# A change to a kernel

A Trainium2 kernel in raw Bass. Each change is traced through the code before it is run; then its result is given, and at the end why.

## The inputs

The reference program's inputs, by name, type and shape:

~~~text
x: float32 [16, 100, 128]
ctx_1024: float32 [16, 1444, 128]
mask_BxSxS2_ik0: int32 [16, 100, 1444]
mask_Bx1x1xS2_ik0: int32 [16, 1, 1, 1444]
L0_xattn_W: float32 [128, 128]
L0_xattn_b: float32 [128]
L0_ffn_routers: float32 [4, 128, 16]
L0_ffn_W1: float32 [16, 128, 512]
L0_ffn_W2: float32 [16, 512, 128]
L1_xattn_wq: float32 [128, 128]
L1_xattn_bq: float32 [128]
L1_xattn_wk: float32 [128, 128]
L1_xattn_bk: float32 [128]
L1_xattn_wv: float32 [128, 128]
L1_xattn_bv: float32 [128]
L1_xattn_wo: float32 [128, 128]
L1_xattn_bo: float32 [128]
L1_ffn_W_r: float32 [128, 128]
L1_ffn_W_k: float32 [128, 128]
L1_ffn_W_v: float32 [128, 128]
L1_ffn_mu_r: float32 [128]
L1_ffn_mu_k: float32 [128]
L2_xattn_wq: float32 [128, 128]
L2_xattn_bq: float32 [128]
L2_xattn_wk: float32 [128, 128]
L2_xattn_bk: float32 [128]
L2_xattn_wv: float32 [128, 128]
L2_xattn_bv: float32 [128]
L2_xattn_wo: float32 [128, 128]
L2_xattn_bo: float32 [128]
L2_ffn_router_w: float32 [128, 64]
L2_ffn_router_b: float32 [64]
L2_ffn_w1: float32 [64, 128, 32]
L2_ffn_b1: float32 [64, 32]
L2_ffn_w2: float32 [64, 32, 128]
L2_ffn_b2: float32 [64, 128]
L2_ffn_sw1: float32 [2, 128, 256]
L2_ffn_sb1: float32 [2, 256]
L2_ffn_sw2: float32 [2, 256, 128]
L2_ffn_sb2: float32 [2, 128]
L3_xattn_Wq: float32 [128, 128]
L3_xattn_bq: float32 [128]
L3_xattn_Wkv: float32 [128, 256]
L3_xattn_bkv: float32 [256]
L3_xattn_Wproj: float32 [128, 128]
L3_xattn_bproj: float32 [128]
L3_xattn_gq: float32 [8]
L3_xattn_gk: float32 [8]
L3_ffn_Wg: float32 [128, 8]
L3_ffn_W1: float32 [8, 128, 512]
L3_ffn_b1: float32 [8, 512]
L3_ffn_W2: float32 [8, 512, 128]
L3_ffn_b2: float32 [8, 128]
~~~

## The kernel

This version passes the check below. Parts that the changes do not touch are left out, as marked.

~~~python
from contextlib import ExitStack
# ... lines 2 to 7 stand in the diff
X = mybir.AxisListType.X
B, SQ, D = 16, 100, 128
SK = 1444
NT = B * SQ
KT = (SK + 127) // 128
KLAST = SK - 128 * (KT - 1)
H, HD = 16, 8
GH = 4
GROUPS = H // GH
GQ = GH * SQ
HALF = 2 * GQ
SLOTS = 2 * KT
TG = 4
BG = B // TG
NTG = NT // TG
E0, FF, L0 = 16, 512, 4
FC = FF // 128
E2, H2, K2 = 64, 32, 8
# ... lines 26 to 32 left out
KCHUNKS = [(0, 512), (512, 512), (1024, SK - 1024)]
SAFE = 60.0
def rows(t):
    return 128 if t < KT - 1 else KLAST
class Chain:
    def __init__(self, eng, sem, per=0):
        self.eng, self.sem, self.per, self.base, self.n = eng, sem, per, 0, 0
    def begin(self, b):
        assert self.n in (0, self.per), (self.n, self.per)
        self.base, self.n = b * self.per, 0
    def done(self, ins):
        ins.then_inc(self.sem, 1)
        self.n += 1
        self.eng.wait_ge(self.sem, self.base + self.n)
class Scope:
# ... lines 48 to 58 left out
    def sb(self, name, shape, dtype=F32):
        return self.stack.enter_context(self.nc.sbuf_tensor(f"{self.tag}_{name}", shape, dtype))
    def ps(self, name, shape):
        return self.stack.enter_context(self.nc.psum_tensor(f"{self.tag}_{name}", shape, F32))
    def sem(self, name):
        self.taken.append(self.nc.alloc_semaphore(f"{self.tag}_{name}"))
        return self.taken[-1]
    def sems(self, names):
        return [self.sem(n) for n in names.split()]
    def block(self):
        return self.stack.enter_context(self.nc.Block())
def setup(nc, k, ins):
    with Scope(nc, "setup") as c:
        x_in, filled, cut, made = c.sems("x_in filled cut made")
        block = c.block()
        @block.sync
        def _(sp):
            sp.dma_start(k.x[:, :, :], ins["x"].rearrange("b q d -> q b d")).then_inc(x_in, 16)
            sp.wait_ge(x_in, 16)
        @block.gpsimd
# ... lines 79 to 102 stand in the diff
            select(k.ident[:, :], [[-1, 128]], 0, 1, ALU.not_equal, 1.0)
# ... lines 104 to 110 stand in the diff
            dve.wait_ge(made, 1)
            ch = Chain(dve, made)
            ch.n = 1
            ch.done(dve.tensor_reduce(k.groupmask[:, :], k.headmask[:, :].rearrange("p (g j) -> p j g", j=GH), X, ALU.add))
            ch.done(dve.tensor_scalar(k.negident[:, :], k.ident[0:H, 0:H], -1.0, None, ALU.mult))
def layernorm(nc, k, tag):
    with Scope(nc, tag) as c:
# ... lines 118 to 121 left out
        step, var_ready, std_ready, xn_ready, turned_ready, copied = c.sems("step var std xn turned copied")
        block = c.block()
        @block.vector
        def _(dve):
# ... lines 126 to 132 left out
            dve.tensor_scalar(var[:, :], spread[:, :], 1.0 / D, 1e-5, ALU.mult, ALU.add).then_inc(var_ready, 1)
            dve.wait_ge(std_ready, 1)
            ch.done(dve.reciprocal(inv[:, :], std[:, :]))
            for g in range(TG):
                s = slice(g * BG, (g + 1) * BG)
                dve.tensor_tensor(square[:, s, :], centred[:, s, :],
                                  inv[:, s].unsqueeze(2).to_broadcast([SQ, BG, D]), ALU.mult).then_inc(xn_ready, 1)
# ... lines 140 to 153 left out
def l0_attention(nc, k, ins):
    with Scope(nc, "l0a") as c:
        qT = c.sb("qT", [128, B, SQ])
        w = c.sb("w", [128, D])
        bias = c.sb("b", [128, 1])
# ... lines 159 to 164 left out
        probs = c.sb("probs", [SQ, 2, SK])
# ... lines 166 to 170 left out
        py = c.ps("py", [128, 2, 512])
        w_in, q_made, q_kept = c.sems("w_in q_made q_kept")
        ctxT_in = c.sems("ctxT_in0 ctxT_in1")
        ctx_in = c.sems("ctx_in0 ctx_in1")
        mask_in = c.sems("mask_in0 mask_in1")
        q1_ready, scored, masked, maxed, exped, turned, kept, outed, added, step = c.sems(
# ... lines 177 to 179 left out
        def _(sp):
            sp.dma_start(w[:, :], ins["L0_xattn_W"]).then_inc(w_in, 16)
            sp.dma_start(bias[:, :], ins["L0_xattn_b"]).then_inc(w_in, 16)
            def load(b, j, again):
                if again:
                    sp.wait_ge(scored, b - 1)
                sp.dma_start(ctxT[:, j, :], ins["ctxT"][b]).then_inc(ctxT_in[j], 16)
                if again:
                    sp.wait_ge(masked, b - 1)
                sp.dma_start(mask[:, j, :], ins["mask_BxSxS2_ik0"][b]).then_inc(mask_in[j], 16)
                if again:
                    sp.wait_ge(outed, b + 1)
                n = 128 * (KT - 1)
                sp.dma_start(ctxN[:, j, 0:KT - 1, :],
                             ins["ctx_1024"][b][0:n, :].rearrange("(t p) d -> p t d", p=128)).then_inc(ctx_in[j], 16)
                sp.dma_start(ctxN[0:KLAST, j, KT - 1, :], ins["ctx_1024"][b][n:SK, :]).then_inc(ctx_in[j], 16)
# ... lines 196 to 268 left out
        def _(dve):
# ... lines 270 to 276 left out
            base = c.sem("dve_step")
            def maxes(b, h, j):
                dve.tensor_copy(q1[:, j, :], qT[:, b, :]).then_inc(q1_ready, 1)
                dve.wait_ge(mask_in[j], 16 * h + 16)
                dve.tensor_scalar(dropped[:, j, :], mask[:, j, :], -1.0, 1.0, ALU.mult, ALU.add).then_inc(masked, 1)
                dve.wait_ge(masked, b + 1)
                dve.wait_ge(scored, b + 1)
                dve.scalar_tensor_tensor(logits[:, j, :], dropped[:, j, :], NEG, ps[0:SQ, j, 0:SK],
                                         ALU.mult, ALU.add).then_inc(base, 1)
                dve.wait_ge(base, b + 1)
                dve.tensor_reduce(negmax[:, j:j + 1], logits[:, j, :], X, ALU.max, negate=True).then_inc(maxed, 1)
            def adds(b, j):
                dve.wait_ge(exped, b + 1)
                dve.reciprocal(inv[:, j:j + 1], total[:, j:j + 1]).then_inc(inv_ready, 1)
                dve.wait_ge(outed, b + 3)
                dve.wait_ge(inv_ready, b + 1)
                dve.scalar_tensor_tensor(k.x[:, b, :], py[0:SQ, j, 0:D], inv[:, j:j + 1], k.x[:, b, :],
                                         ALU.mult, ALU.add).then_inc(added, 1)
            inv_ready = c.sem("inv_ready")
# ... lines 296 to 300 left out
                adds(2 * i + 1, 1)
            maxes(B - 1, B // 2 - 1, 1)
            adds(B - 2, 0)
            adds(B - 1, 1)
def heads_attention(nc, k, ins, layer):
    masked, normed = layer == 2, layer == 3
    with Scope(nc, f"a{layer}") as c:
# ... lines 308 to 337 stand in the diff
            ksq = c.sb("ksq", [128, 512])
            klog = c.sb("klog", [128, 512])
            kinv = c.sb("kinv", [128, 512])
        score = c.ps("score", [128, 6 * 512])
# ... lines 342 to 375 stand in the diff
            batch(0, 0, 0)
            with eng.Fori(0, (B - 2) // 2) as i:
                batch(2 * i + 1, 1, i + 1)
# ... lines 379 to 386 stand in the diff
            if t == 1 and pooled and not (isinstance(b, int) and b < 1):
                eng.wait_ge(misc_full, use(b - 1, "sums") + 1 if not isinstance(b, int) or b > 1 else PRE)
            eng.wait_ge(exped, b * SLOTS + n + 1 + CR_S)
            if t > 1:
                eng.wait_ge(done, b * (KT - 1) + CR_A + t - 1)
            old = probs[0:r, (n - 2) % NP, :] if t == 1 else sums[0:r, j, hf, :]
            eng.tensor_tensor(sums[0:r, j, hf, :], old, probs[0:r, n % NP, :], ALU.add).then_inc(done, 1)
        @block.sync
        def _(sp):
            for n, name in enumerate(("wq", "wk", "wv", "wo")):
                sp.dma_start(w[:, n, :], ins[f"{name}{layer}"]).then_inc(w_in, 16)
            names = ["bq", "bk", "bv"] + (["gq", "gk"] if normed else [])
            for n, name in enumerate(names):
                sp.dma_start(cols[:, n:n + 1], ins[f"{name}{layer}"]).then_inc(cols_in, 16)
            sp.dma_start(bo[:, :], ins[f"bo{layer}"].partition_broadcast(SQ)).then_inc(cols_in, 16)
            if masked:
                sp.dma_start(maskcol[:, :, :], ins["keymask_cols"]).then_inc(cols_in, 16)
            def load(b, j, free_at=None):
# ... lines 405 to 421 stand in the diff
            for g in range(TG):
                pe.matmul(score[:, g * 512:g * 512 + NTG], w[:, 0, :], k.xnT[:, g * NTG:(g + 1) * NTG],
                          start=True, stop=True).then_inc(q_full, 1)
            if normed:
# ... lines 426 to 432 stand in the diff
                if name[0] == "K":
                    if n == 0:
                        pe.wait_ge(ctx_in[j], 16 * hh + 16)
                    a, m = KCHUNKS[n]
                    last = pe.matmul(misc[:, 0:m], w[:, 1, :], ctxT[:, j, a:a + m], start=True, stop=True)
                elif name[0] == "N":
                    a, m = KCHUNKS[n]
                    pe.wait_ge(ksq_ready, pb * 3 + n + 1)
# ... lines 441 to 445 left out
                else:
                    pe.wait_ge(prod_ready, pb + 1)
                    last = pe.matmul(misc[0:1, 0:H], kmax[:, j, 1:2], k.headmask[:, :], start=True, stop=True)
                last.then_inc(misc_full, 1)
            def mix(b, m, j):
                t, hf = m // 2, m % 2
                if m == 0:
                    pe.wait_ge(v_ready, 4 * b + 4)
                    pe.wait_ge(numer_free, b + 1)
                pe.wait_ge(exped, b * SLOTS + m + 1 + CR_S)
                if t == KT - 1:
                    pe.sem_inc(parted, 1)
                for gg in range(2):
                    g = 2 * hf + gg
                    last = pe.matmul(numer[32 * g:32 * g + 32, 0:GQ], v[0:rows(t), j, t, 32 * g:32 * g + 32],
                                     probs[0:rows(t), m % NP, gg * GQ:(gg + 1) * GQ],
                                     start=(t == 0), stop=(t == KT - 1))
                last.then_inc(mixed, 1)
            def maxima(b, j):
                pe.wait_ge(exped, b * SLOTS + CR_S)
                for h in range(H):
# ... lines 467 to 474 stand in the diff
                pe.transpose(misc[0:H, 0:SQ], rowmax[:, :], k.ident[0:SQ, 0:SQ]).then_inc(misc_full, 1)
                pe.wait_ge(shift_ready, b + 1)
            def body(b, j, hh, shifted):
                if not (isinstance(b, int) and b == B):
                    if shifted:
                        maxima(b, j)
                    else:
                        pe.sem_inc(max_full, H)
                        pe.sem_inc(misc_full, 1)
                for n in range(SLOTS):
                    end = isinstance(b, int) and b == B
                    if end and n > Y:
                        break
                    if not end:
                        t, hf = n // 2, n % 2
# ... lines 490 to 500 stand in the diff
                            if s == n and hh is not None:
                                piece(b, name, 1 - j, b + 1, hh)
                    if not (isinstance(b, int) and b == 0):
                        if n == SUMS:
# ... lines 505 to 519 stand in the diff
                    if n >= 2 and not end:
                        mix(b, n - 2, j)
            def batch(b, j, hh):
                if isinstance(b, int) and b == B:
# ... lines 524 to 531 stand in the diff
                    body(b, j, hh, True)
                with pe.Else():
# ... lines 534 to 539 stand in the diff
            act.sem_inc(exped, CR_S)
            act.wait_ge(cols_in, COLS)
            steps = Chain(act, a_step)
# ... lines 543 to 551 stand in the diff
                n = int(name[-1])
# ... lines 553 to 571 stand in the diff
                    act.activation(klog[:, 0:m], misc[:, 0:m], ACT.Ln, bias=eps[:, 0:1]).then_inc(misc_free, 1)
                    act.wait_ge(misc_free, use(b, name) + 2)
                    act.wait_ge(kinv_used, 3 * pb + n + 1)
                    act.activation(kinv[:, 0:m], klog[:, 0:m], ACT.Exp, scale=-0.5).then_inc(kinv_ready, 1)
            def batch(b, j, hh):
                if isinstance(b, int) and b == B:
                    return
                for n in range(SLOTS):
                    t, hf = n // 2, n % 2
                    r = rows(t)
                    if masked and n == 0:
# ... lines 583 to 590 stand in the diff
                    for name, s in at.items():
                        if s == n and hh is not None and name != "bound":
                            evacuate(b, name, 1 - j, b + 1)
            for name in prep:
                if name != "bound":
                    evacuate(-1, name, 0, 0)
            whole(act, batch)
        @block.gpsimd
        def _(pool):
            pool.sem_inc(summed_p, CR_A)
# ... lines 601 to 609 stand in the diff
                for n in range(1, SLOTS, 2):
                    if n >= 3:
# ... lines 612 to 618 stand in the diff
        def _(dve):
            dve.sem_inc(summed_v, CR_A)
            dve.sem_inc(mixed, CR_M)
            dve.sem_inc(misc_free, 1)
            dve.sem_inc(numer_free, 1)
            dve.sem_inc(max_free, 2)
            if normed:
                dve.sem_inc(kinv_used, 1)
            steps = Chain(dve, v_step)
            if normed:
                steps.done(dve.memset(eps[:, :], 1e-6))
            dve.wait_ge(cols_in, COLS)
            if masked:
                steps.done(dve.tensor_scalar(droppedcol[:, :, :], maskcol[:, :, :], 0, NEG * HSCALE, ALU.is_equal, ALU.mult))
            for g in range(TG):
                dve.wait_ge(q_full, g + 1)
                steps.done(dve.tensor_scalar(qT[:, g * BG:(g + 1) * BG, :],
# ... lines 636 to 680 stand in the diff
                        dve.wait_ge(mixed, b * SLOTS + CR_M)
                    full = [t for t in range(4 * n, 4 * n + 4) if rows(t) == 128]
                    dve.tensor_copy(v[:, j, full[0]:full[-1] + 1, :],
                                    misc[:, 0:128 * len(full)].rearrange("p (t d) -> p t d", d=D)).then_inc(v_ready, 1)
                    if len(full) < 4:
                        dve.tensor_copy(v[0:KLAST, j, KT - 1, :], misc[0:KLAST, 384:384 + D]).then_inc(v_ready, 1)
# ... lines 687 to 694 stand in the diff
                    step(dve.tensor_reduce(bound[:, j:j + 1], misc[0:1, 0:H], X, ALU.max))
                    dve.sem_inc(misc_free, 1)
                    step(dve.tensor_scalar(bound[:, j:j + 1], bound[:, j:j + 1], SAFE / HSCALE, -1.0, ALU.is_lt, ALU.mult))
                    dve.tensor_scalar(unsafe[:, j:j + 1], bound[:, j:j + 1], 1.0, None, ALU.add).then_inc(flag_ready, 1)
            prep_steps = Chain(dve, v_step)
            prep_steps.n = steps.n
            step = prep_steps.done
            for name in prep:
                piece(-1, name, 0, 0, 0)
            def finish(b, j, n):
                if n == 1:
                    dve.wait_ge(mixed, b * SLOTS + CR_M)
                    dve.tensor_tensor(own[:, :, :], numer[:, 0:GQ].rearrange("p (j q) -> p j q", j=GH),
                                      k.groupmask[:, :].unsqueeze(2).to_broadcast([128, GH, SQ]),
                                      ALU.mult).then_inc(numer_free, 1)
                    dve.wait_ge(numer_free, b + 1)
# ... lines 711 to 720 stand in the diff
                    dve.sem_inc(misc_free, 1)
            def maxima(b, j):
                if not (isinstance(b, int) and b == 0):
                    dve.wait_ge(scored, b * SLOTS)
                if masked:
# ... lines 726 to 737 stand in the diff
                        dve.wait_ge(max_free, b * H + h + 3)
                dve.wait_ge(misc_full, use(b, "max") + 1)
                dve.tensor_tensor(shift[:, :, :], misc[0:H, 0:SQ].unsqueeze(1).to_broadcast([H, H, SQ]),
                                  k.negident[:, :].unsqueeze(2).to_broadcast([H, H, SQ]), ALU.mult).then_inc(shift_ready, 1)
                dve.wait_ge(shift_ready, b + 1)
                dve.sem_inc(misc_free, 1)
            MSTEPS = 2 + H
            m_step = c.sem("m_step")
            def batch(b, j, hh):
                nonlocal step
                end = isinstance(b, int) and b == B
                if not end:
                    dve.wait_ge(flag_ready, b + 1)
                    dve.sem_inc(parted, 1)
# ... lines 752 to 754 left out
                    with dve.Else():
                        if masked:
                            dve.sem_inc(m_step, MSTEPS)
                        dve.sem_inc(max_free, H)
                        dve.sem_inc(shift_ready, 1)
                        dve.sem_inc(misc_free, 1)
                fin.n = 0
                fin.base = b * fin.per
                step = fin.done
                for n in range(SLOTS):
                    if not end and n % 2 == 0 and n >= 2:
                        add(dve, summed_v, b, n, j, False)
# ... lines 767 to 773 stand in the diff
                        if s == n and hh is not None:
                            piece(b, name, 1 - j, b + 1, hh)
                if isinstance(b, int) and b == B - 1:
                    while fin.n < fin.per:
                        dve.sem_inc(f_step, 1)
                        fin.n += 1
            whole(dve, batch)
def softmax_rows(dve, act_done, ch, logits, top, e, total, inv, probs, exp_ready, exped, E):
    wide = lambda a: a.unsqueeze(2).to_broadcast([SQ, B, E])
    ch.done(dve.tensor_reduce(top[:, :], logits[:, :, :], X, ALU.max))
    dve.tensor_tensor(e[:, :, :], logits[:, :, :], wide(top[:, :]), ALU.subtract).then_inc(exp_ready, 1)
# ... lines 785 to 797 left out
def l1_ffn(nc, k, ins):
    with Scope(nc, "f1") as c:
# ... lines 800 to 806 left out
        part = c.sb("part", [SQ, B, D])
        ps = c.ps("ps", [128, TG, 512])
        pv = c.ps("pv", [128, TG, 512])
        w_in, k_full, relued, squared, r_full, gated, v_full, step = c.sems(
# ... lines 811 to 868 left out
def l2_ffn(nc, k, ins):
    with Scope(nc, "f2") as c:
# ... lines 871 to 877 left out
        logits, e, probs, left, chosen, weights = (
# ... lines 879 to 882 left out
        own = c.sb("own", [E2, 2, BG, SQ])
# ... lines 884 to 887 left out
        py = c.ps("py", [128, 2, 512])
# ... lines 889 to 959 left out
        def _(pe):
# ... lines 961 to 974 left out
            def group(g):
# ... lines 976 to 989 left out
                for j in range(BG):
                    to = py[0:SQ, 0, j * D:(j + 1) * D]
# ... lines 992 to 999 left out
def dense_block(nc, k, ins, tag, layer, E, func, gates, acc, biased):
    with Scope(nc, tag) as c:
# ... lines 1002 to 1004 left out
        own = c.sb("own", [SQ, 2, B])
        hidden = c.sb("hidden", [128, 2, FC, NTG])
        ph = c.ps("ph", [128, 4, 512])
        py = c.ps("py", [128, 2, 512])
        w_in = c.sems("w_in0 w_in1")
        h_full, h_ready, y_full, y_added, own_ready, step = c.sems(
# ... lines 1011 to 1014 left out
        def _(sp):
            def load(e, j, again=True):
                if again:
                    sp.wait_ge(y_full, TG * e - TG + 2)
                sp.dma_start(w1[:, j, :], ins[f"L{layer}_W1"][e]).then_inc(w_in[j], 16)
                sp.dma_start(w2[:, j, :, :], ins[f"L{layer}_W2"][e].rearrange("(c p) d -> p c d", p=128)).then_inc(w_in[j], 16)
                if biased:
                    sp.dma_start(b1[:, j, :], ins[f"L{layer}_b1"][e]).then_inc(w_in[j], 16)
# ... lines 1023 to 1029 left out
        def _(pe):
# ... lines 1031 to 1038 left out
            def down(e, j, g, prev=0):
# ... lines 1040 to 1042 left out
                gg = (g - prev) % TG
# ... lines 1044 to 1064 left out
        def _(act):
            act.sem_inc(h_ready, FC)
            def ups(e, i, j):
                if biased:
                    act.wait_ge(w_in[j], W_IN * i + W_IN)
                for g in range(TG):
                    s = TG * e + g
                    act.wait_ge(y_full, s + 1)
                    for ci in range(FC):
                        act.wait_ge(h_full, FC * s + ci + 1)
                        act.activation(hidden[:, g % 2, ci, :], ph[:, ci, 0:NTG], func,
                                       bias=(b1[:, j, ci:ci + 1] if biased else 0.0)).then_inc(h_ready, 1)
# ... lines 1077 to 1098 left out
def l0_ffn(nc, k, ins):
    with Scope(nc, "f0") as o:
# ... lines 1101 to 1103 left out
        for layer in range(L0):
            with Scope(nc, f"f0r{layer}") as c:
                logits, e, probs, hit, onehot = (c.sb(n, [SQ, B, E0]) for n in "logits e probs hit onehot".split())
                top, total, inv = (c.sb(n, [SQ, B]) for n in "top total inv".split())
                ps = c.ps("ps", [128, 512])
                r_in, routed, exp_ready, exped, step = c.sems("r_in routed exp_ready exped step")
# ... lines 1110 to 1157 left out
def l3_ffn(nc, k, ins):
    with Scope(nc, "f3") as o:
        gates = o.sb("gates", [SQ, B, E3])
        with Scope(nc, "f3r") as c:
            wg = c.sb("wg", [128, E3])
            b2 = c.sb("b2", [E3, D])
            logits, e, probs, hit, one1, one2, rest, pos, before, keep, left = (
# ... lines 1165 to 1172 left out
            r_in, routed, exp_ready, exped, ones_ready, counted, gated, turned, turned_in, b2_full, step, s_step = c.sems(
# ... lines 1174 to 1209 left out
            def _(dve):
# ... lines 1211 to 1246 left out
                dve.tensor_tensor(gates[:, :, :], before[:, :, :], left[:, :, :], ALU.add).then_inc(gated, 1)
# ... lines 1248 to 1252 left out
def store(nc, k, out):
    with Scope(nc, "store") as c:
        (stored,) = c.sems("stored")
# ... lines 1256 to 1261 left out
    pass
def program(nc, ins, out, stages=8):
    k = Shared()
    with Scope(nc, "k") as c:
        k.x = c.sb("x", [SQ, B, D])
        k.xnT = c.sb("xnT", [128, NT])
        k.ident = c.sb("ident", [128, 128])
# ... lines 1269 to 1275 stand in the diff
        k.ones = c.sb("ones", [128, 128])
        k.backwards = c.sb("backwards", [128, E2])
        k.best = c.sb("best", [SQ, B])
        setup(nc, k, ins)
        steps = [
            lambda: l0_attention(nc, k, ins),
            lambda: l0_ffn(nc, k, ins),
# ... lines 1283 to 1341 left out
    ins = {n: nc.dram_tensor(f"in_{n}", a.shape, mybir.dt.from_np(a.dtype), kind="ExternalInput").ap()
           for n, a in arrays.items()}
# ... lines 1344 to 1347 left out
~~~

## The check

Each version is built for the chip and then run in the instruction-level simulator with its race detector on. The run must end, and the outputs must be finite and agree with the reference within bounds. A version can fail by a data race, a semaphore race, a deadlock, NaN or inf, wrong values, a read of memory that it has not written, or a refusal by the build. The simulator fills memory that was never written with NaN and refuses most reads of bytes that still belong to an earlier tile. The race detector takes semaphore waits and drains, with what follows from them, as order. Queue order serves between TensorE's matmuls and transposes, except in the row-tile case below; on another engine it does not order a compute instruction's write after an earlier compute instruction's read, whatever the distance. It also counts as data races, when nothing orders them, two engines on one PSUM bank and 32-partition quadrant, reads included; two matmuls from different row tiles of one tiling mode into one bank and quadrant; and two Pool instructions in which different Q7 cores both read or both write the same 16 partitions, the cores being counted from each operand's start partition. A wait on an engine's compute instruction covers its earlier compute instructions. Most reads of SBUF or PSUM bytes last written under another tensor's name are refused, padding included.

## Change 1, to the kernel above

~~~diff
--- before.py
+++ after.py
@@ -2,6 +2,7 @@
 import concourse.bass as bass
 from concourse import mybir
 F32 = mybir.dt.float32
+F32R = mybir.dt.float32r
 I32 = mybir.dt.int32
 ALU = mybir.AluOpType
 ACT = mybir.ActivationFunctionType
@@ -79,24 +80,21 @@
         def _(pool):
             pool.memset(k.ident[:, :], 0.0).then_inc(filled, 1)
             pool.memset(k.headmask[:, :], 1.0).then_inc(filled, 1)
-            pool.memset(k.headcols[:, :, :], 1.0).then_inc(filled, 1)
             pool.memset(k.blockavg[:, :], 1.0 / HD).then_inc(filled, 1)
             pool.memset(k.expertcols[:, :, :], 1.0).then_inc(filled, 1)
             pool.memset(k.lower[:, :], 1.0).then_inc(filled, 1)
             pool.memset(k.ones[:, :], 1.0).then_inc(filled, 1)
-            pool.wait_ge(filled, 7)
+            pool.wait_ge(filled, 6)
             def select(t, pattern, base, mult, op, fill=0.0):
                 pool.affine_select(out=t, in_=t, pattern=pattern, base=base, channel_multiplier=mult,
                                    compare_op=op, fill=fill).then_inc(cut, 1)
             per = E2 // HC2
             select(k.headmask[:, :], [[-HD, H]], 0, 1, ALU.is_ge)
-            select(k.headcols[:, :, :], [[-HD, H], [1, 128]], 0, 0, ALU.is_ge)
             select(k.blockavg[:, :].rearrange("p (h d) -> p h d", d=HD), [[-HD, H], [0, HD]], 0, 1, ALU.is_ge)
             select(k.expertcols[:, :, :].rearrange("e c (j f) -> e (c j) f", f=H2),
                    [[-1, E2], [0, H2]], 0, 1, ALU.is_ge)
-            pool.wait_ge(cut, 4)
+            pool.wait_ge(cut, 3)
             select(k.headmask[:, :], [[HD, H]], HD - 1, -1, ALU.is_ge)
-            select(k.headcols[:, :, :], [[HD, H], [-1, 128]], HD - 1, 0, ALU.is_ge)
             select(k.blockavg[:, :].rearrange("p (h d) -> p h d", d=HD), [[HD, H], [0, HD]], HD - 1, -1, ALU.is_ge)
             select(k.expertcols[:, :, :].rearrange("e c (j f) -> e (c j) f", f=H2),
                    [[1, E2], [0, H2]], 0, -1, ALU.is_ge)
@@ -104,7 +102,7 @@
             select(k.lower[:, :], [[1, 128]], 0, -1, ALU.is_gt)
             pool.iota(k.backwards[:, :], [[-1, E2]], base=E2, channel_multiplier=0,
                       allow_small_or_imprecise_dtypes=True).then_inc(cut, 1)
-            pool.wait_ge(cut, 11)
+            pool.wait_ge(cut, 9)
             pool.sem_inc(made, 1)
         @block.vector
         def _(dve):
@@ -308,30 +306,36 @@
         w = c.sb("w", [128, 4, D])
         cols = c.sb("cols", [128, 8])
         bo = c.sb("bo", [SQ, D])
-        qT = c.sb("qT", [128, B, SQ])
+        qrep = c.sb("qrep", [128, GROUPS, B, SQ])
         qmax = c.sb("qmax", [128, B])
         ctxT = c.sb("ctxT", [128, 2, SK])
-        kT = c.sb("kT", [128, 2, SK])
+        kT = c.sb("kT", [128, SK])
+        khigh = c.sb("khigh", [128, SK])
+        kstack = c.sb("kstack", [128, 2, GROUPS * SK + 128 - KLAST], F32R)
         v = c.sb("v", [128, 2, KT, D])
-        qblock = c.sb("qblock", [128, 2, H, SQ])
+        qstack = c.sb("qstack", [128, 2, H, SQ], F32R)
         NP = 6
         probs = c.sb("probs", [128, NP, HALF])
         sums = c.sb("sums", [128, 2, 2, HALF])
         own = c.sb("own", [128, GH, SQ])
-        att = c.sb("att", [128, 4, SQ])
+        att = c.sb("att", [128, 5, SQ])
         kmax = c.sb("kmax", [128, 2, 2])
         bound = c.sb("bound", [1, 2])
         unsafe = c.sb("unsafe", [1, 2], I32)
         rowmax = c.sb("rowmax", [SQ, H])
-        shift = c.sb("shift", [H, H, SQ])
+        shift = k.xnT[0:H, :].rearrange("h (a q) -> h a q", q=SQ)
+        early = probs[:, :, :].rearrange("p n c -> p (n c)")
+        qT = early[:, 0:NT].rearrange("p (b q) -> p b q", q=SQ)
+        qsq = early[:, NT:2 * NT]
+        qparts = sums[:, :, :, :].rearrange("p n h c -> p n (h c)")
         if masked:
-            maskrow = c.sb("maskrow", [128, 2, SK], I32)
-            valid = c.sb("valid", [128, 2, SK])
+            maskrow = c.sb("maskrow", [128, SK], I32)
+            valid = c.sb("valid", [128, SK])
             anyvalid = c.sb("anyvalid", [128, 2])
             maskcol = c.sb("maskcol", [128, B, KT], I32)
             droppedcol = c.sb("droppedcol", [128, B, KT])
             keybias = c.sb("keybias", [128, 2, KT])
-            lifted = c.sb("lifted", [SQ, SK])
+            lifted = kT[0:SQ, :]
             weight = c.sb("weight", [SQ, 1])
         if normed:
             eps = c.sb("eps", [128, 1])
@@ -342,34 +346,38 @@
         numer = c.ps("numer", [128, 512])
         misc = c.ps("misc", [128, 512])
         slot_ps = score[:, :].rearrange("p (s g c) -> p s g c", s=3, g=2)
-        w_in, cols_in, q_full, q_free, q_ready, q_step = c.sems("w_in cols_in q_full q_free q_ready q_step")
-        ctx_in, row_in = c.sems("ctx_in0 ctx_in1"), c.sems("row_in0 row_in1")
+        w_in, cols_in, q_full, q_free, q_ready = c.sems("w_in cols_in q_full q_free q_ready")
+        ctx_in, row_in = c.sems("ctx_in0 ctx_in1"), c.sem("row_in")
         scored, exped, mixed, summed_v, summed_p = c.sems("scored exped mixed summed_v summed_p")
         misc_full, misc_free = c.sems("misc_full misc_free")
-        k_ready, v_ready, qblock_ready, numer_free, att_ready = c.sems("k_ready v_ready qblock_ready numer_free att_ready")
-        prod_ready, flag_ready = c.sems("prod_ready flag_ready")
+        k_made, k_high, k_split, stack_in, q_split, rep_in, v_ready, qstack_ready, numer_free, att_ready = c.sems(
+            "k_made k_high k_split stack_in q_split rep_in v_ready qstack_ready numer_free att_ready")
+        prod_ready, flag_ready, tail_clear = c.sems("prod_ready flag_ready tail_clear")
         max_full, max_free, shift_ready = c.sems("max_full max_free shift_ready")
         valid_ready, bias_ready, ksq_ready, kraw_ready, kinv_ready, kinv_used = c.sems(
             "valid_ready bias_ready ksq_ready kraw_ready kinv_ready kinv_used")
-        v_step, f_step, a_step, parted = c.sems("v_step f_step a_step parted")
+        v_step, f_step, a_step, parted, blocked = c.sems("v_step f_step a_step parted blocked")
         block = c.block()
         if normed:
-            at = dict(K0=6, N0=8, K1=9, N1=11, K2=12, N2=14, V0=15, V1=16, V2=17, bound=20)
+            uses = dict(K0=2, sums=3, N0=4, y=5, K1=6, N1=7, K2=8, N2=9, V0=11, V1=13, V2=15, bound=17)
         else:
-            at = dict(K0=7, K1=9, K2=11, V0=13, V1=15, V2=17, bound=20)
-        prep = list(at)
-        uses = ["max", "sums", "y"] + prep
-        PRE, USES = len(prep), len(uses)
-        SUMS, Y = 3, 5
+            uses = dict(sums=3, K0=4, y=5, K1=6, K2=7, V0=11, V1=13, V2=15, bound=17)
+        SUMS, Y = uses["sums"], uses["y"]
+        prep = [n for n in uses if n not in ("sums", "y")]
+        at = {n: uses[n] for n in prep}
+        order = ["max"] + list(uses)
+        PRE, USES = len(prep), len(order)
         def use(b, name):
             if isinstance(b, int):
                 if b < 0:
                     return prep.index(name)
-                if b == 0 and name == "max":
-                    return PRE
+                if b == 0:
+                    return PRE + (["max"] + prep).index(name)
+                if b == B - 1:
+                    return PRE + b * USES - 2 + ["max", "sums", "y"].index(name)
                 if b == B:
-                    return use(B - 1, "y") + uses.index(name)
-            return PRE + b * USES - 2 + uses.index(name)
+                    return use(B - 1, "y") + ["max", "sums", "y"].index(name)
+            return PRE + b * USES - 2 + order.index(name)
         COLS = 16 * (4 + (2 if normed else 0) + (1 if masked else 0))
         CR_S, CR_M, CR_A = 3, NP, 3
         def whole(eng, batch):
@@ -379,8 +387,6 @@
                 batch(2 * i + 2, 0, i + 1)
             batch(B - 1, 1, None)
             batch(B, 0, None)
-        def qblock_flat(g):
-            return qblock[:, 0, :, :].rearrange("p h q -> p (h q)")[:, g * NTG:(g + 1) * NTG]
         def add(eng, done, b, n, j, pooled):
             t, hf = n // 2, n % 2
             r = rows(t)
@@ -405,17 +411,44 @@
                 if free_at is not None:
                     sp.wait_ge(misc_full, free_at)
                 sp.dma_start(ctxT[:, j, :], ins["ctxT"][b]).then_inc(ctx_in[j], 16)
+            def load_row(b):
                 if masked:
-                    if free_at is not None:
-                        sp.wait_ge(valid_ready, b - 1)
-                    sp.dma_start(maskrow[:, j, :], ins["keymask"][b].partition_broadcast(128)).then_inc(row_in[j], 16)
+                    if not isinstance(b, int) or b > 0:
+                        sp.wait_ge(valid_ready, b)
+                    sp.dma_start(maskrow[:, :], ins["keymask"][b].partition_broadcast(128)).then_inc(row_in, 16)
+            def restack(b, j):
+                sp.wait_ge(k_split, 3 * b + 3)
+                if not isinstance(b, int) or b >= 2:
+                    sp.sem_inc(parted, 1)
+                    sp.wait_ge(scored, (b - 1) * SLOTS)
+                for g in range(GROUPS):
+                    for part, src in enumerate((khigh, kT, khigh, kT)):
+                        sp.dma_start(kstack[32 * part:32 * part + 32, j, g * SK:(g + 1) * SK].bitcast(F32),
+                                     src[32 * g:32 * g + 32, :]).then_inc(stack_in, 16)
             load(0, 0)
+            load_row(0)
             load(1, 1)
+            for g in range(GROUPS):
+                for part, n in enumerate((0, 0, 1, 1)):
+                    if g == 0 and part in (0, 2):
+                        sp.wait_ge(q_split, n + 1)
+                    sp.dma_start(qrep[32 * part:32 * part + 32, g, :, :].rearrange("p b q -> p (b q)"),
+                                 qparts[32 * g:32 * g + 32, n, :]).then_inc(rep_in, 16)
+            restack(0, 0)
+            load_row(1)
             load(2, 0, use(-1, "V2") + 1)
+            restack(1, 1)
+            load_row(2)
+            load(3, 1, use(0, "V2") + 1)
             with sp.Fori(0, (B - 4) // 2) as i:
-                load(2 * i + 3, 1, use(2 * i, "V2") + 1)
-                load(2 * i + 4, 0, use(2 * i + 1, "V2") + 1)
-            load(B - 1, 1, use(B - 4, "V2") + 1)
+                for n in range(2):
+                    b = 2 * i + 1 + n
+                    restack(b + 1, n)
+                    load_row(b + 2)
+                    load(b + 3, n, use(b, "V2") + 1)
+            restack(B - 2, 0)
+            load_row(B - 1)
+            restack(B - 1, 1)
         @block.tensor
         def _(pe):
             pe.wait_ge(w_in, 64)
@@ -426,7 +459,7 @@
                 for g in range(TG):
                     pe.wait_ge(q_ready, g + 1)
                     pe.matmul(score[:, g * 512:g * 512 + NTG], k.blockavg[:, :],
-                              qblock_flat(g), start=True, stop=True).then_inc(q_full, 1)
+                              qsq[:, g * NTG:(g + 1) * NTG], start=True, stop=True).then_inc(q_full, 1)
             def piece(b, name, j, pb, hh):
                 pe.wait_ge(misc_free, use(b, name) + 1)
                 n = int(name[-1]) if name != "bound" else 0
@@ -467,8 +500,9 @@
                     pe.wait_ge(max_free, b * H + h + 1)
                     for a, m in KCHUNKS:
                         at_ = (h % 2) * 1536 + a
-                        last = pe.matmul(score[0:SQ, at_:at_ + m], qblock[:, j, h, :], kT[:, j, a:a + m],
-                                         start=True, stop=True)
+                        g = h // GH
+                        last = pe.matmul(score[0:SQ, at_:at_ + m], qstack[:, j, h, :],
+                                         kstack[:, j, g * SK + a:g * SK + a + m], start=True, stop=True)
                     last.then_inc(max_full, 1)
                 pe.wait_ge(max_free, b * H + H + 2)
                 pe.wait_ge(misc_free, use(b, "max") + 1)
@@ -490,11 +524,11 @@
                         pe.wait_ge(exped, b * SLOTS + n + 1)
                         for gg in range(2):
                             g = 2 * hf + gg
-                            to = score[0:rows(t), (n % 3) * 1024 + gg * 512:(n % 3) * 1024 + gg * 512 + GQ]
-                            last = pe.matmul(to, kT[:, j, t * 128:t * 128 + rows(t)], qblock[:, j, g * GH:(g + 1) * GH, :],
-                                             start=True, stop=not shifted)
+                            to = score[:, (n % 3) * 1024 + gg * 512:(n % 3) * 1024 + gg * 512 + GQ]
+                            last = pe.matmul(to, kstack[:, j, g * SK + t * 128:g * SK + (t + 1) * 128],
+                                             qstack[:, j, g * GH:(g + 1) * GH, :], start=True, stop=not shifted)
                             if shifted:
-                                last = pe.matmul(to, k.ones[0:H, 0:rows(t)], shift[:, g * GH:(g + 1) * GH, :],
+                                last = pe.matmul(to, k.ones[0:H, :], shift[:, g * GH:(g + 1) * GH, :],
                                                  start=False, stop=True)
                         last.then_inc(scored, 1)
                         for name, s in at.items():
@@ -505,15 +539,15 @@
                             pe.wait_ge(summed_v, b * (KT - 1) + CR_A)
                             pe.wait_ge(summed_p, b * (KT - 1) + CR_A)
                             pe.wait_ge(misc_free, use(b, "sums") + 1)
-                            for h in range(H):
-                                last = pe.matmul(misc[:, 0:SQ], k.headcols[:, h, :],
-                                                 sums[:, 1 - j, h // 8, (h % 8) * SQ:(h % 8 + 1) * SQ],
-                                                 start=(h == 0), stop=(h == H - 1))
+                            for g in range(GROUPS):
+                                last = pe.matmul(misc[32 * g:32 * g + 32, 0:GQ], k.ones[:, 0:32],
+                                                 sums[:, 1 - j, g // 2, (g % 2) * GQ:(g % 2 + 1) * GQ],
+                                                 start=True, stop=True)
                             last.then_inc(misc_full, 1)
                         if n == Y:
                             pe.wait_ge(att_ready, b)
                             pe.wait_ge(misc_free, use(b, "y") + 1)
-                            pe.matmul(misc[0:SQ, 0:D], att[:, 3, :], w[:, 3, :],
+                            pe.matmul(misc[0:SQ, 0:D], att[:, 4, :], w[:, 3, :],
                                       start=True, stop=True).then_inc(misc_full, 1)
                         if n < 2:
                             mix(b - 1, SLOTS - 2 + n, 1 - j)
@@ -524,8 +558,8 @@
                     body(b, j, hh, False)
                     return
                 pe.wait_ge(flag_ready, b + 1)
-                pe.wait_ge(k_ready, 3 * b + 3)
-                pe.wait_ge(qblock_ready, b + 1)
+                pe.wait_ge(stack_in, 256 * b + 256)
+                pe.wait_ge(qstack_ready, b + 1)
                 pe.sem_inc(parted, 1)
                 flag = pe.value_load(unsafe[0:1, j:j + 1], min_val=0, max_val=1)
                 with pe.If(flag):
@@ -534,6 +568,7 @@
                     body(b, j, hh, False)
             for name in prep:
                 piece(-1, name, 0, 0, 0)
+            pe.wait_ge(tail_clear, 1)
             whole(pe, batch)
         @block.scalar
         def _(act):
@@ -543,9 +578,9 @@
             if normed:
                 for g in range(TG):
                     act.wait_ge(q_full, TG + g + 1)
-                    steps.done(act.activation(probs[:, 0, 0:NTG], score[:, g * 512:g * 512 + NTG], ACT.Ln,
+                    steps.done(act.activation(klog[:, 0:NTG], score[:, g * 512:g * 512 + NTG], ACT.Ln,
                                               bias=eps[:, 0:1]))
-                    act.activation(sums[:, 0, g // 2, (g % 2) * NTG:(g % 2 + 1) * NTG], probs[:, 0, 0:NTG], ACT.Exp,
+                    act.activation(qparts[:, 0, g * NTG:(g + 1) * NTG], klog[:, 0:NTG], ACT.Exp,
                                    scale=-0.5).then_inc(q_free, 1)
                     act.wait_ge(q_free, g + 1)
             def evacuate(b, name, j, pb):
@@ -553,19 +588,19 @@
                 a, m = KCHUNKS[n]
                 if name[0] == "K" and not masked:
                     act.wait_ge(misc_full, use(b, name) + 1)
-                    if not (isinstance(b, int) and b <= 0) and n == 0:
-                        act.wait_ge(scored, b * SLOTS)
+                    if not (isinstance(b, int) and b < 0) and n == 0:
+                        act.wait_ge(stack_in, 256 * pb)
                     if normed:
-                        act.activation(kT[:, j, a:a + m], misc[:, 0:m], ACT.Identity,
+                        act.activation(kT[:, a:a + m], misc[:, 0:m], ACT.Identity,
                                        bias=cols[:, 1:2]).then_inc(kraw_ready, 1)
                         act.activation(ksq[:, 0:m], misc[:, 0:m], ACT.Square, bias=cols[:, 1:2]).then_inc(ksq_ready, 1)
                         act.wait_ge(ksq_ready, 3 * pb + n + 1)
                         act.wait_ge(kraw_ready, 3 * pb + n + 1)
                         act.sem_inc(misc_free, 1)
                     else:
-                        act.activation(kT[:, j, a:a + m], misc[:, 0:m], ACT.Identity,
-                                       bias=cols[:, 1:2]).then_inc(k_ready, 1)
-                        act.wait_ge(k_ready, 3 * pb + n + 1)
+                        act.activation(kT[:, a:a + m], misc[:, 0:m], ACT.Identity,
+                                       bias=cols[:, 1:2]).then_inc(k_made, 1)
+                        act.wait_ge(k_made, 3 * pb + n + 1)
                         act.sem_inc(misc_free, 1)
                 if name[0] == "N":
                     act.wait_ge(misc_full, use(b, name) + 1)
@@ -583,8 +618,9 @@
                         act.wait_ge(bias_ready, b + 1)
                     act.wait_ge(scored, b * SLOTS + n + 1)
                     act.wait_ge(mixed, b * SLOTS + n + 1 + (CR_M - NP))
+                    tb = NP // 2
                     act.wait_ge(summed_p if hf else summed_v,
-                                b * (KT - 1) + (max(1, t - 3) + CR_A if t >= 3 else t + 1))
+                                b * (KT - 1) + CR_A + (max(1, t - tb) if t >= tb else t + 1 - tb))
                     act.activation(probs[0:r, n % NP, :].rearrange("p (g q) -> p g q", g=2),
                                    slot_ps[0:r, n % 3, :, 0:GQ], ACT.Exp, scale=HSCALE,
                                    bias=(keybias[0:r, j, t:t + 1] if masked else 0.0)).then_inc(exped, 1)
@@ -601,9 +637,13 @@
             def block_queries(b, j):
                 if not isinstance(b, int) or b >= 2:
                     pool.wait_ge(scored, (b - 1) * SLOTS)
-                pool.tensor_tensor(qblock[:, j, :, :], qT[:, b, :].unsqueeze(1).to_broadcast([128, H, SQ]),
-                                   k.headmask[:, :].unsqueeze(2).to_broadcast([128, H, SQ]),
-                                   ALU.mult).then_inc(qblock_ready, 1)
+                for g in range(GROUPS):
+                    last = pool.tensor_tensor(qstack[:, j, g * GH:(g + 1) * GH, :],
+                                              qrep[:, g, b, :].unsqueeze(1).to_broadcast([128, GH, SQ]),
+                                              k.groupmask[:, :].unsqueeze(2).to_broadcast([128, GH, SQ]), ALU.mult)
+                    last.then_inc(blocked, 1)
+                pool.wait_ge(blocked, GROUPS * b + GROUPS)
+                pool.sem_inc(qstack_ready, 1)
             def batch(b, j, hh):
                 if isinstance(b, int) and b == B:
                     return
@@ -612,7 +652,7 @@
                         add(pool, summed_p, b, n, j, True)
                     if n == 9 and hh is not None:
                         block_queries(b + 1, 1 - j)
-            pool.wait_ge(q_step, 1)
+            pool.wait_ge(rep_in, 256)
             block_queries(0, 0)
             whole(pool, batch)
         @block.vector
@@ -636,45 +676,56 @@
                                              score[:, g * 512:g * 512 + NTG].rearrange("p (b q) -> p b q", q=SQ),
                                              cols[:, 0:1], None, ALU.add))
                 if normed:
-                    dve.tensor_tensor(qblock_flat(g).rearrange("p (b q) -> p b q", q=SQ), qT[:, g * BG:(g + 1) * BG, :],
+                    dve.tensor_tensor(qsq[:, g * NTG:(g + 1) * NTG].rearrange("p (b q) -> p b q", q=SQ), qT[:, g * BG:(g + 1) * BG, :],
                                       qT[:, g * BG:(g + 1) * BG, :], ALU.mult).then_inc(q_ready, 1)
             if normed:
                 for g in range(TG):
                     dve.wait_ge(q_free, g + 1)
                     steps.done(dve.scalar_tensor_tensor(
                         qT[:, g * BG:(g + 1) * BG, :], qT[:, g * BG:(g + 1) * BG, :], cols[:, 3:4],
-                        sums[:, 0, g // 2, (g % 2) * NTG:(g % 2 + 1) * NTG].rearrange("p (b q) -> p b q", q=SQ),
+                        qparts[:, 0, g * NTG:(g + 1) * NTG].rearrange("p (b q) -> p b q", q=SQ),
                         ALU.mult, ALU.mult))
+            dve.memset(kstack[:, :, GROUPS * SK:].bitcast(F32), 0.0).then_inc(tail_clear, 1)
             steps.done(dve.tensor_reduce(qmax[:, :], qT[:, :, :], X, ALU.max, apply_absolute_value=True))
-            dve.sem_inc(q_step, 1)
+            dve.tensor_copy(qparts[:, 0, :].bitcast(F32R), early[:, 0:NT]).then_inc(q_split, 1)
+            dve.wait_ge(q_split, 1)
+            dve.tensor_tensor(qparts[:, 1, :].bitcast(F32R), early[:, 0:NT], qparts[:, 0, :], ALU.subtract).then_inc(q_split, 1)
             steps.done(dve.tensor_tensor(k.x[:, :, :], k.x[:, :, :], bo[:, :].unsqueeze(1).to_broadcast([SQ, B, D]), ALU.add))
-            fin = Chain(dve, f_step, 8 if masked else 7)
+            fin = Chain(dve, f_step, 10 if masked else 9)
             def piece(b, name, j, pb, hh):
                 n = int(name[-1]) if name != "bound" else 0
                 if name[0] == "K" and masked:
                     a, m = KCHUNKS[n]
                     if n == 0:
-                        dve.wait_ge(row_in[j], 16 * hh + 16)
-                        dve.tensor_scalar(valid[:, j, :], maskrow[:, j, :], 0, None, ALU.not_equal).then_inc(valid_ready, 1)
+                        dve.wait_ge(row_in, 16 * pb + 16)
+                        dve.tensor_scalar(valid[:, :], maskrow[:, :], 0, None, ALU.not_equal).then_inc(valid_ready, 1)
                         dve.wait_ge(valid_ready, pb + 1)
+                        if not (isinstance(b, int) and b < 0):
+                            dve.wait_ge(stack_in, 256 * pb)
                         if not (isinstance(b, int) and b <= 0):
-                            dve.wait_ge(scored, b * SLOTS)
                             dve.wait_ge(exped, b * SLOTS + CR_S)
-                        step(dve.tensor_reduce(anyvalid[:, j:j + 1], valid[:, j, :], X, ALU.max))
+                        step(dve.tensor_reduce(anyvalid[:, j:j + 1], valid[:, :], X, ALU.max))
                         dve.tensor_scalar(keybias[:, j, :], droppedcol[:, pb, :], anyvalid[:, j:j + 1], None,
                                           ALU.mult).then_inc(bias_ready, 1)
                     dve.wait_ge(misc_full, use(b, name) + 1)
-                    dve.scalar_tensor_tensor(kT[:, j, a:a + m], misc[:, 0:m], cols[:, 1:2], valid[:, j, a:a + m],
-                                             ALU.add, ALU.mult).then_inc(k_ready, 1)
-                    dve.wait_ge(k_ready, 3 * pb + n + 1)
+                    dve.scalar_tensor_tensor(kT[:, a:a + m], misc[:, 0:m], cols[:, 1:2], valid[:, a:a + m],
+                                             ALU.add, ALU.mult).then_inc(k_made, 1)
+                    dve.wait_ge(k_made, 3 * pb + n + 1)
                     dve.sem_inc(misc_free, 1)
                 if name[0] == "N":
                     a, m = KCHUNKS[n]
                     dve.wait_ge(kinv_ready, 3 * pb + n + 1)
-                    dve.scalar_tensor_tensor(kT[:, j, a:a + m], kT[:, j, a:a + m], cols[:, 4:5], kinv[:, 0:m],
-                                             ALU.mult, ALU.mult).then_inc(k_ready, 1)
-                    dve.wait_ge(k_ready, 3 * pb + n + 1)
+                    dve.scalar_tensor_tensor(kT[:, a:a + m], kT[:, a:a + m], cols[:, 4:5], kinv[:, 0:m],
+                                             ALU.mult, ALU.mult).then_inc(k_made, 1)
+                    dve.wait_ge(k_made, 3 * pb + n + 1)
                     dve.sem_inc(kinv_used, 1)
+                if name[0] == ("N" if normed else "K"):
+                    a, m = KCHUNKS[n]
+                    dve.wait_ge(k_made, 3 * pb + n + 1)
+                    dve.tensor_copy(khigh[:, a:a + m].bitcast(F32R), kT[:, a:a + m]).then_inc(k_high, 1)
+                    dve.wait_ge(k_high, 3 * pb + n + 1)
+                    dve.tensor_tensor(kT[:, a:a + m].bitcast(F32R), kT[:, a:a + m], khigh[:, a:a + m],
+                                      ALU.subtract).then_inc(k_split, 1)
                 if name[0] == "V":
                     dve.wait_ge(misc_full, use(b, name) + 1)
                     if n == 0 and not (isinstance(b, int) and b <= 0):
@@ -687,8 +738,8 @@
                     dve.wait_ge(v_ready, 4 * pb + n + 1 + (len(full) < 4))
                     dve.sem_inc(misc_free, 1)
                 if name == "bound":
-                    dve.wait_ge(k_ready, 3 * pb + 3)
-                    step(dve.tensor_reduce(kmax[:, j, 0:1], kT[:, j, :], X, ALU.max, apply_absolute_value=True))
+                    dve.wait_ge(k_high, 3 * pb + 3)
+                    step(dve.tensor_reduce(kmax[:, j, 0:1], khigh[:, :], X, ALU.max, apply_absolute_value=True))
                     dve.tensor_scalar(kmax[:, j, 1:2], kmax[:, j, 0:1], qmax[:, pb:pb + 1] if isinstance(pb, int)
                                       else qmax[:, bass.ds(pb, 1)], None, ALU.mult).then_inc(prod_ready, 1)
                     dve.wait_ge(misc_full, use(b, name) + 1)
@@ -711,10 +762,13 @@
                     fin.done(dve.tensor_reduce(att[:, 0, :], own[:, :, :].rearrange("p j q -> p q j"), X, ALU.add))
                 if n == SUMS:
                     dve.wait_ge(misc_full, use(b, "sums") + 1)
-                    fin.done(dve.reciprocal(att[:, 1, :], misc[:, 0:SQ]))
+                    fin.done(dve.tensor_tensor(own[:, :, :], misc[:, 0:GQ].rearrange("p (j q) -> p j q", j=GH),
+                                               k.groupmask[:, :].unsqueeze(2).to_broadcast([128, GH, SQ]), ALU.mult))
                     dve.sem_inc(misc_free, 1)
-                    fin.done(dve.tensor_tensor(att[:, 2, :], att[:, 0, :], att[:, 1, :], ALU.mult))
-                    dve.tensor_scalar(att[:, 3, :], att[:, 2, :], cols[:, 2:3], None, ALU.add).then_inc(att_ready, 1)
+                    fin.done(dve.tensor_reduce(att[:, 1, :], own[:, :, :].rearrange("p j q -> p q j"), X, ALU.add))
+                    fin.done(dve.reciprocal(att[:, 2, :], att[:, 1, :]))
+                    fin.done(dve.tensor_tensor(att[:, 3, :], att[:, 0, :], att[:, 2, :], ALU.mult))
+                    dve.tensor_scalar(att[:, 4, :], att[:, 3, :], cols[:, 2:3], None, ALU.add).then_inc(att_ready, 1)
                 if n == Y:
                     dve.wait_ge(misc_full, use(b, "y") + 1)
                     fin.done(dve.tensor_tensor(k.x[:, b - 1, :], k.x[:, b - 1, :], misc[0:SQ, 0:D], ALU.add))
@@ -726,12 +780,12 @@
                     s = Chain(dve, m_step, MSTEPS)
                     s.begin(b)
                     s.done(dve.tensor_scalar(weight[:, :], anyvalid[0:SQ, j:j + 1], -NEG, None, ALU.mult))
-                    s.done(dve.tensor_scalar(valid[0:SQ, j, :], valid[0:SQ, j, :], -1.0, weight[:, 0:1], ALU.add, ALU.mult))
+                    s.done(dve.tensor_scalar(valid[0:SQ, :], valid[0:SQ, :], -1.0, weight[:, 0:1], ALU.add, ALU.mult))
                 for h in range(H):
                     dve.wait_ge(max_full, b * H + h + 1)
                     src = score[0:SQ, (h % 2) * 1536:(h % 2) * 1536 + SK]
                     if masked:
-                        s.done(dve.tensor_tensor(lifted[:, :], src, valid[0:SQ, j, :], ALU.add))
+                        s.done(dve.tensor_tensor(lifted[:, :], src, valid[0:SQ, :], ALU.add))
                         src = lifted[:, :]
                     dve.tensor_reduce(rowmax[:, h:h + 1], src, X, ALU.max).then_inc(max_free, 1)
                     if masked:
@@ -767,7 +821,7 @@
                     if not (isinstance(b, int) and b == 0) and n in (1, SUMS, Y):
                         finish(b, j, n)
                     elif isinstance(b, int) and b == 0 and n == 1:
-                        for _ in range(4):
+                        for _ in range(6):
                             dve.sem_inc(f_step, 1)
                             fin.n += 1
                     for name, s in at.items():
@@ -1269,7 +1323,6 @@
         k.negident = c.sb("negident", [H, H])
         k.headmask = c.sb("headmask", [128, H])
         k.groupmask = c.sb("groupmask", [128, GH])
-        k.headcols = c.sb("headcols", [128, H, 128])
         k.blockavg = c.sb("blockavg", [128, 128])
         k.expertcols = c.sb("expertcols", [E2, HC2, 128])
         k.lower = c.sb("lower", [128, 128])
~~~

### Trace

1. The hunks, in order.
- Import: `F32R`.
- Two setup hunks: `headcols` goes; waits become `filled` 6, `cut` 3 and 9.
- Buffers: new `qrep`, `khigh`, `kstack` and `qstack` (both F32R). `kT`, `maskrow` and `valid` become single. `shift` views `xnT`; `qT` and `qsq` view `probs`; `qparts` views `sums`; `lifted` views `kT`.
- New semaphores, slot table and `use`; `qblock_flat` is removed.
- SP: `load_row`, `restack` (`stack_in`), `qrep` DMAs (`rep_in`).
- PE: `qsq`, F32R score matmuls over 128 columns, four sums matmuls, waits on `stack_in`, `qstack_ready`, `tail_clear`.
- ACT: `klog` and `qparts` at start, a `stack_in` wait before `kT`, `tb`.
- Pool: four products, `blocked`, `rep_in`.
- DVE: high/low splits, tail memset, longer `finish`, `fin` 9/10, padding 6.
- `program`: `headcols` dropped.

2. Setup counts: six memsets remain, so `filled` reaches 6. Three selects come first. Then 3 + 3 + ident + lower + iota gives 9.

3. Space per partition, masked layer (KT = 12, KLAST = 36):
- `qrep` 25600, `kstack` 2·5868·4 = 46944, `ctxT` 11552, `kT` + `khigh` 11552.
- `v` 12288, `qstack` 12800, `probs` 19200, `sums` 12800, small tiles about 6400, masked tiles about 13200.
- That makes about 172300. Shared tiles add about 17100 plus `expertcols`.
- The `HC2` line is left out. At E2·H2/128 = 16 it gives 8192, for a total near 197600 against about 212992.

4. Does `use` count `misc` uses in issue order? Plain layer: PRE = 7, USES = 10.
- Batch 0 spans 7..14, and batch 1 begins at 7+10−2 = 15.
- Batch 15 has 155, 156, 157; batch 16 has sums 158 and y 159.
- Slots 3, 4, 5, 6, 7, 11, 13, 15, 17 rise in dictionary order, and the normed table rises too.
- In `add`, a symbolic b = 1 in the normed layer waits on PRE+1, the "max" use of batch 0, long past.

5. Can the slot chain block? Normed layer: PE's sums at slot 3 needs ACT's K0 release at slot 2. That release waits `stack_in` 256·pb, a value PE itself met at the batch start. N0 at slot 4 needs DVE's release at slot 3, and y needs ACT's N0 release. Each dependency points to an earlier slot. The `tb` formula gives 3+(t+1−3) = t+1 for t < 3, the old value.

6. SP order.
- `restack(0,0)` waits `k_split` 3 from prep, whose inputs `load(0,0)` and `load_row(0)` are already issued.
- First trip: b = 1, n = 0 gives `restack(2,0)`, `load_row(3)`, `load(4,0,…)`. The load waits for V2 of batch 1, the last reader of context 2 in buffer 0.
- Last trip: b = 12 gives `restack(13,1)`, `load_row(14)`, `load(15,1)`. The tail adds restacks 14 and 15 and row 15.
- Parities agree and every batch is served.

7. Can different DMAs meet a `stack_in` wait? Each restack is 16 DMAs × 16 = 256. The Trainium skill's "DMA: Bandwidth & Descriptors" warns that two DMA sets in flight on one semaphore can fill each other's count. Restack b+1 waits `k_split` 3(b+1)+3. That value comes from K matmuls issued after PE's `stack_in` wait, and from `kT` writes after ACT's or DVE's wait on 256·pb, so both waits precede the next set. For `row_in`, `load_row(pb+1)` waits `valid_ready` pb+1, which follows DVE's `row_in` wait.

8. Single `kT` and `khigh`.
- ACT, or DVE when masked, overwrites `kT` only after `stack_in` 256·pb, when the previous restack has finished reading it.
- The `khigh` copy waits `k_made`, downstream of that wait. The in-place subtract waits `k_high`.
- "bound" reads `khigh` through `step`, which waits for completion.
- `lifted` is written after `max_full`, behind PE's `stack_in` wait. Its reduce is waited on through `max_free` before K0 runs.
- The dropped `scored` waits guarded the old `kT` buffer, which PE no longer reads. `keybias` keeps its `exped` wait.

9. `kstack` reads. At t = 11 the columns are g·1444+1408..+1536. For g < 3 they run into group g+1, written by the same restack. For g = 3 they end at 5868, in the tail that the memset fills, ordered by `pe.wait_ge(tail_clear, 1)`. Overwrites wait `scored` (b−1)·24, the end of batch b−2. The extra PSUM rows 36..127 lie in the banks guarded by the `exped` wait, and ACT reads only `0:r`.

10. Aliases at start.
- `early` holds 4800 ≥ 3200 elements, and each `qparts` row is 1600 = NT.
- The copy into `qparts[:, 0]` follows `steps.done` on its readers.
- SP waits `q_split` 1 and 2 before the DMAs of the matching part.
- The first writes to `probs` and `sums` follow `scored` ← `qstack_ready` ← `rep_in` 256 ← `q_split` 2, so the DMA reads and the reads of `early` are complete.
- `shift` is written after DVE's `q_full` waits.
- All views keep their tensor's name and are written before being read.

11. Values.
- Parts (high, low, high, low) of K against (high, high, low, low) of Q give all four cross terms.
- `groupmask[p, j]` is 1 for (p//8)%4 = j, which depends only on p mod 32, so it fits each replica.
- The sums matmul writes quadrant g from head columns of group g. The Trainium skill's "PSUM — Partial Sum Buffer" says groups in different quadrants of a bank are independent, so `start=True` four times is sound.
- Mask, reduce and reciprocal then give each partition its head's denominator.

12. Chains: `finish` has 1+4+1 = 6 steps, matching the padding. "bound" adds 3, giving 9, and masked adds 1, giving 10. `blocked` reaches 4b+4. All Pool operands start at partition 0 in SBUF, so each Q7 core keeps its own 16 partitions.

13. Legality.
- The restack DMAs are F32 to F32 through `.bitcast(F32)`. They avoid the cast that, by the same DMA page, a float32r destination always causes and only GpSimd may issue.
- Both score operands are F32R and start at partition 0, with moving widths 400, 512 and 420.
- The Trainium skill does not say whether a float32r matmul may consume bytes written as F32 by a DMA or memset, or whether Pool may write float32r. This stays open, and the printed lines do not decide it.

14. No printed line yields a race, a stuck wait, an unwritten read or a wrong product. The riskiest new access is the overwrite of the single `kT` while restack DMAs read it, closed by `act.wait_ge(stack_in, 256 * pb)` and its DVE twin. The open risk is a build refusal over float32r, which would be met first if it exists. The forecast is a pass, with moderate confidence.

Verdict before the run: it passes the check (chance of passing: 52 in 100).

### Result

The version passed the check.

## Why change 1 passed

A near version read memory that it had not written, or went out of bounds:

~~~text
RuntimeError: Attempt to read data for sbuf tensor a1_kstack (id: 119) accessed memory that's potentially conflicting with
  - l0a_probs (line 61, 
~~~

From that version to this one:

~~~diff
--- before.py
+++ after.py
@@ -353,5 +353,5 @@
         k_made, k_high, k_split, stack_in, q_split, rep_in, v_ready, qstack_ready, numer_free, att_ready = c.sems(
             "k_made k_high k_split stack_in q_split rep_in v_ready qstack_ready numer_free att_ready")
-        prod_ready, flag_ready = c.sems("prod_ready flag_ready")
+        prod_ready, flag_ready, tail_clear = c.sems("prod_ready flag_ready tail_clear")
         max_full, max_free, shift_ready = c.sems("max_full max_free shift_ready")
         valid_ready, bias_ready, ksq_ready, kraw_ready, kinv_ready, kinv_used = c.sems(
@@ -420,4 +420,5 @@
                 sp.wait_ge(k_split, 3 * b + 3)
                 if not isinstance(b, int) or b >= 2:
+                    sp.sem_inc(parted, 1)
                     sp.wait_ge(scored, (b - 1) * SLOTS)
                 for g in range(GROUPS):
@@ -568,4 +569,5 @@
             for name in prep:
                 piece(-1, name, 0, 0, 0)
+            pe.wait_ge(tail_clear, 1)
             whole(pe, batch)
         @block.scalar
@@ -684,4 +686,5 @@
                         qparts[:, 0, g * NTG:(g + 1) * NTG].rearrange("p (b q) -> p b q", q=SQ),
                         ALU.mult, ALU.mult))
+            dve.memset(kstack[:, :, GROUPS * SK:].bitcast(F32), 0.0).then_inc(tail_clear, 1)
             steps.done(dve.tensor_reduce(qmax[:, :], qT[:, :, :], X, ALU.max, apply_absolute_value=True))
             dve.tensor_copy(qparts[:, 0, :].bitcast(F32R), early[:, 0:NT]).then_inc(q_split, 1)
~~~

The easiest place to break is the stationary operand of the score matmul, `kstack[:, j, g * SK + t * 128:g * SK + (t + 1) * 128]`. It always takes 128 columns, although the last key tile has only KLAST = 36. At t = 11 and g = 3 it covers columns 5740 to 5868, while the restack DMAs write only up to `GROUPS * SK` = 5776. No DMA touches the remaining 92 columns (128 − 36).

The line `dve.memset(kstack[:, :, GROUPS * SK:].bitcast(F32), 0.0).then_inc(tail_clear, 1)` writes those columns for both buffers under the name `kstack`. The line `pe.wait_ge(tail_clear, 1)` orders that write before the first batch.

The near version lacks both lines. It also lacks `sp.sem_inc(parted, 1)` in `restack`, which writes no byte of `kstack`. Its message names a read of `a1_kstack` conflicting with `l0a_probs`, bytes left by the earlier attention scope. The message does not name the instruction, but in the printed lines only this matmul reads `kstack` past column 5776. The rule comes from the check: most reads of SBUF or PSUM bytes last written under another tensor's name are refused, padding included.

The tail columns feed only PSUM rows 36 to 127, and ACT reads `0:r`. On the chip the stale bytes would likely not reach an output (not run).

The trace in hindsight. Step 9 decided the case: it took the g = 3 read to column 5868 and closed it with the memset and `pe.wait_ge(tail_clear, 1)`. Step 14 ranked the `kT` overwrite as the riskiest access, whereas the near run failed on `kstack`. The pass settles the doubt of step 13 for this kernel: the build accepts its float32r matmuls on bytes written as F32 by the restack DMAs and the tail memset, and its Pool write to float32r, which says nothing about the chip. It also shows that the tiles fit, though not the exact total of step 3, which guessed `HC2` from a left-out line.

To carry over. When a matmul operand is widened to a full 128 columns over a ragged last tile, compute its highest column for the last group. Then check that every byte up to it is written under that tensor's name, with a wait before the first read.
